# Prologue schedule of the AdaLN block kernel: weight-dequantisation steps re-interleaved with the first tile's scan, transpose and normalisation work, with the Pool engine's order matched to it

A Trainium2 kernel in raw Bass, reviewed for correctness before it was run.

## The reference

~~~python
import numpy as np
import jax
import jax.numpy as jnp
def _softmax(x, axis=-1):
    return jax.nn.softmax(x, axis=axis)
def _gelu(x):
    return jax.nn.gelu(x, approximate=True)
def _silu(x):
    return jax.nn.silu(x)
def _sigmoid(x):
    return jax.nn.sigmoid(x)
def _layernorm(x, axis=-1, eps=1e-05):
    m = jnp.mean(x, axis=axis, keepdims=True)
    v = jnp.var(x, axis=axis, keepdims=True)
    return (x - m) / jnp.sqrt(v + eps)
def _scatter_add(tgt, idx, src, axis=0):
    return tgt.at[idx].add(src)
def _segment_sum(src, seg, n):
    return jax.ops.segment_sum(src, seg, n)
kernel_name = 'mk_adaln_d1_jaxref_r4_ca555a'
def setup_inputs(seed: int=0):
    np.random.seed(seed)
    _w = jnp.asarray
    def _L0_attn_setup():
        import jax, jax.numpy as jnp
        import numpy as np
        B, T, D, R = (8, 512, 512, 4)
        key = jax.random.key(seed)
        ks = jax.random.split(key, 9)
        u = jax.random.normal(ks[0], (B, T, D), dtype=jnp.float32)
        a = 3.0 + 0.2 * jax.random.uniform(ks[1], (D,), dtype=jnp.float32)
        b = 0.02 * jax.random.normal(ks[2], (D,), dtype=jnp.float32)
        c = 0.02 * jax.random.normal(ks[3], (D,), dtype=jnp.float32)
        d = 0.02 * jax.random.normal(ks[4], (D,), dtype=jnp.float32)
        gate_w = jax.random.normal(ks[5], (D, D), dtype=jnp.float32) / np.float32(np.sqrt(D))
        gate_b = jnp.zeros((D,), dtype=jnp.float32)
        d_lr_u = 0.02 * jax.random.normal(ks[6], (D, R), dtype=jnp.float32)
        d_lr_v = 0.02 * jax.random.normal(ks[7], (R, D), dtype=jnp.float32)
        return {'u': u, 'a': a, 'b': b, 'c': c, 'd': d, 'gate_w': gate_w, 'gate_b': gate_b, 'd_lr_u': d_lr_u, 'd_lr_v': d_lr_v}
    _L0_attn_in = _L0_attn_setup()
    def _L0_ffn_setup():
        import jax, jax.numpy as jnp
        import numpy as np
        _FP4_LUT = jnp.array([0.0, 0.5, 1.0, 1.5, 2.0, 3.0, 4.0, 6.0, -0.0, -0.5, -1.0, -1.5, -2.0, -3.0, -4.0, -6.0], dtype=jnp.float32)
        GROUP_SIZE = 128
        EPS = 1e-06
        def _dequant_fp4(packed_i32, scales_f16, group_size):
            out_f, in_p = packed_i32.shape
            w = packed_i32.astype(jnp.uint32)
            shifts = jnp.arange(8, dtype=jnp.uint32) * 4
            nib = w[:, :, None] >> shifts & jnp.uint32(15)
            vals = _FP4_LUT[nib.astype(jnp.int32)].reshape(out_f, in_p * 8)
            s = scales_f16.astype(jnp.float32).T
            s_full = jnp.repeat(s, group_size, axis=1)
            return vals * s_full
        key = jax.random.key(seed)
        k1, k2, k3, k4, k5 = jax.random.split(key, 5)
        B, S, H, I = (4, 512, 512, 1408)
        x = jax.random.normal(k1, (B, S, H), dtype=jnp.float32)
        gate_up_packed = jax.random.randint(k2, (2 * I, H // 8), 0, 2147483647, dtype=jnp.int32)
        gate_up_scales = jax.random.uniform(k3, (H // GROUP_SIZE, 2 * I), dtype=jnp.float32).astype(jnp.float16)
        down_packed = jax.random.randint(k4, (H, I // 8), 0, 2147483647, dtype=jnp.int32)
        down_scales = jax.random.uniform(k5, (I // GROUP_SIZE, H), dtype=jnp.float32).astype(jnp.float16)
        return {'x': x, 'gate_up_packed': gate_up_packed, 'gate_up_scales': gate_up_scales, 'down_packed': down_packed, 'down_scales': down_scales}
    _L0_ffn_in = _L0_ffn_setup()
    _L0_c = _w((lambda *s: np.random.randn(*s).astype(np.float32) * 0.05)(4, 512))
    _L0_wmod = _w((lambda *s: np.random.randn(*s).astype(np.float32) * 0.05)(512, 6 * 512) * 512 ** (-0.5))
    _d = {'L0_attn_u': _L0_attn_in['u'], 'L0_attn_a': _L0_attn_in['a'], 'L0_attn_b': _L0_attn_in['b'], 'L0_attn_c': _L0_attn_in['c'], 'L0_attn_d': _L0_attn_in['d'], 'L0_attn_gate_w': _L0_attn_in['gate_w'], 'L0_attn_gate_b': _L0_attn_in['gate_b'], 'L0_attn_d_lr_u': _L0_attn_in['d_lr_u'], 'L0_attn_d_lr_v': _L0_attn_in['d_lr_v'], 'L0_ffn_gate_up_packed': _L0_ffn_in['gate_up_packed'], 'L0_ffn_gate_up_scales': _L0_ffn_in['gate_up_scales'], 'L0_ffn_down_packed': _L0_ffn_in['down_packed'], 'L0_ffn_down_scales': _L0_ffn_in['down_scales'], 'L0_c': _L0_c, 'L0_wmod': _L0_wmod}
    _x0 = _d['L0_attn_u']
    _d['L0_attn_u'] = jax.random.normal(jax.random.fold_in(jax.random.key(seed), 1), (4, 2048, 512), dtype=_x0.dtype)
    del _x0
    return _d
def reference(L0_attn_u, L0_attn_a, L0_attn_b, L0_attn_c, L0_attn_d, L0_attn_gate_w, L0_attn_gate_b, L0_attn_d_lr_u, L0_attn_d_lr_v, L0_ffn_gate_up_packed, L0_ffn_gate_up_scales, L0_ffn_down_packed, L0_ffn_down_scales, L0_c, L0_wmod):
    def _L0_attn_ref(u, a, b, c, d, gate_w, gate_b, d_lr_u, d_lr_v):
        import jax, jax.numpy as jnp
        import numpy as np
        B, T, D, R = (8, 512, 512, 4)
        Bs, Ts, Ds = u.shape
        rank = d_lr_u.shape[1]
        g = jax.nn.sigmoid(jnp.einsum('btd,ed->bte', u, gate_w) + gate_b)
        u_g = u * g
        aa = jnp.tanh(a)
        u_mean = jnp.mean(u_g, axis=1, keepdims=True)
        d_lr = u_mean @ d_lr_u @ d_lr_v / max(1.0, float(rank))
        d_eff = d + d_lr
        G = jnp.cumprod(jnp.broadcast_to(aa, (Ts, Ds)), axis=0)
        bu = b * u_g
        G_safe = G.at[0].set(jnp.maximum(G[0], 1e-06))
        z = bu / G_safe
        s = G * jnp.cumsum(z, axis=1)
        y = c * s + d_eff * u_g
        return y
    def _L0_ffn_ref(x, gate_up_packed, gate_up_scales, down_packed, down_scales):
        import jax, jax.numpy as jnp
        import numpy as np
        _FP4_LUT = jnp.array([0.0, 0.5, 1.0, 1.5, 2.0, 3.0, 4.0, 6.0, -0.0, -0.5, -1.0, -1.5, -2.0, -3.0, -4.0, -6.0], dtype=jnp.float32)
        GROUP_SIZE = 128
        EPS = 1e-06
        def _dequant_fp4(packed_i32, scales_f16, group_size):
            out_f, in_p = packed_i32.shape
            w = packed_i32.astype(jnp.uint32)
            shifts = jnp.arange(8, dtype=jnp.uint32) * 4
            nib = w[:, :, None] >> shifts & jnp.uint32(15)
            vals = _FP4_LUT[nib.astype(jnp.int32)].reshape(out_f, in_p * 8)
            s = scales_f16.astype(jnp.float32).T
            s_full = jnp.repeat(s, group_size, axis=1)
            return vals * s_full
        I = gate_up_packed.shape[0] // 2
        w_gu = _dequant_fp4(gate_up_packed, gate_up_scales, GROUP_SIZE)
        w_down = _dequant_fp4(down_packed, down_scales, GROUP_SIZE)
        gate_up = jnp.einsum('bsh,oh->bso', x, w_gu)
        gate, up = (gate_up[..., :I], gate_up[..., I:])
        h = jax.nn.silu(gate) * up
        y = jnp.einsum('bsi,hi->bsh', h, w_down)
        rms = jnp.sqrt(jnp.mean(y * y, axis=-1, keepdims=True) + EPS)
        return y / rms
    x = L0_attn_u
    mod = (_silu(L0_c) @ L0_wmod).reshape(L0_c.shape[0], 6, 1, -1)
    sa, ca, ga, sb, cb, gb = (mod[:, 0], mod[:, 1], mod[:, 2], mod[:, 3], mod[:, 4], mod[:, 5])
    ga = (2 * (ga >= 0) - 1) * jnp.maximum(jnp.abs(ga), 0.25)
    gb = (2 * (gb >= 0) - 1) * jnp.maximum(jnp.abs(gb), 0.25)
    h = _layernorm(x, axis=-1) * (1 + ca) + sa
    x = x + ga * _L0_attn_ref(h, L0_attn_a, L0_attn_b, L0_attn_c, L0_attn_d, L0_attn_gate_w, L0_attn_gate_b, L0_attn_d_lr_u, L0_attn_d_lr_v)
    h = _layernorm(x, axis=-1) * (1 + cb) + sb
    x = x + gb * _L0_ffn_ref(h, L0_ffn_gate_up_packed, L0_ffn_gate_up_scales, L0_ffn_down_packed, L0_ffn_down_scales)
    return x
_drawn_inputs = setup_inputs
def setup_inputs(seed=0):
    import zlib
    import numpy as np
    out = dict(_drawn_inputs(seed))
    spreads = {'L0_attn_gate_b': (0.0, 2.0)}
    factors = {'L0_attn_a': 8.0,
     'L0_attn_b': 8.0,
     'L0_attn_c': 8.0,
     'L0_attn_d': 8.0,
     'L0_attn_gate_w': 8.0,
     'L0_attn_d_lr_u': 64.0,
     'L0_attn_d_lr_v': 64.0}
    for name, (base, spread) in spreads.items():
        noise = np.random.default_rng([zlib.crc32(name.encode()), seed]).standard_normal(out[name].shape)
        drawn = base * np.exp(spread * noise) if base else spread * noise
        out[name] = jnp.asarray(drawn.astype(out[name].dtype))
    for name, factor in factors.items():
        out[name] = (out[name] * factor).astype(out[name].dtype)
    return out
~~~

## The kernel before

This version passed the check below.

Parts that the change does not touch are left out, as marked.

~~~python
import numpy as np
import concourse.bass as bass
from concourse import mybir
from contextlib import ExitStack
F32 = mybir.dt.float32
F32R = mybir.dt.float32r
F16 = mybir.dt.float16
I32 = mybir.dt.int32
ALU = mybir.AluOpType
ACT = mybir.ActivationFunctionType
P = 128
def adaln_block_kernel(nc, u, a, b, c, d, gate_w, gate_b, d_lr_u, d_lr_v,
                       gu_packed, gu_scales, dn_packed, dn_scales, cond, wmod, out):
    NB, T, D = u.shape
    HID = gu_packed.shape[0] // 2
    RANK = d_lr_u.shape[1]
    NMOD = wmod.shape[1] // D
    TOK = 512
    NSUB = TOK // P
    TPB = T // TOK
    DC = D // P
    NCH = HID // P
    WPG = P // 8
    SHIFT_UP = 2.0 ** 14
    LN_EPS = 1e-5
    RMS_EPS = 1e-6
    SA, CA, GA, SB, CB, GB = range(6)
    xv = u.rearrange("b (j s p) d -> (b j) s p d", p=P, s=NSUB)
    ov = out.rearrange("b (j s p) d -> (b j) s p d", p=P, s=NSUB)
    ug_dram = nc.dram_tensor("ug_scratch", [NB * TPB, P, DC, TOK], F32).ap()
    xn_dram = nc.dram_tensor("xnew_scratch", [NB * TPB, NSUB, P, D], F32).ap()
    gb_dram = nc.dram_tensor("gb_scratch", [NB, D], F32).ap()
    with ExitStack() as ctx:
        def sb(name, shape, dt, scope=ctx):
            return scope.enter_context(nc.sbuf_tensor(name, shape, dt))
        def pb(name):
            return ctx.enter_context(nc.psum_tensor(name, [P, 512], F32))
        def sem(name):
            return ctx.enter_context(nc.semaphore(name))
        W1 = sb("gu_w1", [P, DC, 2 * HID], F32R)
        W2 = sb("gu_w2", [P, DC, 2 * HID], F32R)
        WG = sb("gate_wT", [P, DC, D], F32)
# ... lines 43 to 63 left out
        rsP = sb("rsP", [P, 2, 2], F32)
        ssq = sb("ssq", [P, NSUB], F32)
        rms = sb("rms", [P, NSUB, 2], F32)
        consts = sb("consts", [P, 3], F32)
        k_pow = consts[:, 0:1]
# ... lines 69 to 95 left out
        S = sb("silu_up", [P, 2, TOK], F32)
# ... lines 97 to 104 left out
        ups = pb("up_ps")
        yps = [pb(f"y_ps{s}") for s in range(NSUB)]
        dq_banks = [ups] + yps[0:2]
        xT_banks = yps[2:4]
        NDQ = len(dq_banks)
        modps = gps
        S_ = {n: sem(n) for n in """
# ... lines 112 to 124 left out
        xab_in = [sem(f"xab_in{i}") for i in range(2)]
        xb_in = [sem(f"xb_in{i}") for i in range(2)]
        fin_in = [sem(f"fin_in{i}") for i in range(NSUB)]
        ug_out = [sem(f"ug_out{i}") for i in range(2)]
        ug_in = sem("ug_in")
        xn_out = [sem(f"xn_out{i}") for i in range(2)]
        y_out = [sem(f"y_out{i}") for i in range(NSUB)]
        START = 1
        STARTED = {"dve": [S_[k] for k in ("gs_ok", "h_ok", "y_used")],
                   "pool": [S_[k] for k in ("out_ok", "h2_ok")],
                   "pe": [S_[k] for k in ("y_mm", "d_mm")], "sp": y_out, "act": [S_["sq_ok"]]}
        def early_tile(m):
            return isinstance(m, int) and m < TPB
        def rows_of(m, s):
            return (xa_b if early_tile(m) and s >= 2 else xa)[:, s % 2, :]
        def hT_of(m):
            return chan_b if early_tile(m) and m % 2 else chan
        def rows_in(eng, m, s):
            if early_tile(m):
                eng.wait_ge((xab_in if s >= 2 else xa_in)[s % 2], 16 * m + 16)
            else:
                eng.wait_ge(xa_in[s % 2], 32 * m - 16 * TPB + 16 * (s // 2) + 16)
        GROUPS = [("gu", g, 1) for g in range(DC)] + [("dn", c_, min(4, NCH - c_)) for c_ in range(0, NCH, 4)]
        FIXES = 4
        UNITS = []
        for gi, (kind, c0, nc_) in enumerate(GROUPS):
            if kind == "gu":
                UNITS += [(gi, o, min(4, 2 * NCH - o), kind, c0, P * o) for o in range(0, 2 * NCH, 4)]
            else:
                UNITS += [(gi, c_, DC, kind, c0 + c_, 0) for c_ in range(nc_)]
        NU = len(UNITS)
        GROUP_END = [sum(1 for x in UNITS if x[0] <= gi) for gi in range(len(GROUPS))]
        def dq_blocks(uu):
            gi, b0, nb_, kind, ch, col = UNITS[uu]
            n_ = GROUPS[gi][2]
            v = nib[:, :].bitcast(F16)
            for i in range(nb_):
                blk = b0 + i if kind == "gu" else i * n_ + b0
                yield v[:, 2 * P * blk + 1:2 * P * (blk + 1):2]
        def dq_dst(uu, which):
            gi, b0, nb_, kind, ch, col = UNITS[uu]
            w = (W1, W2) if kind == "gu" else (V1, V2)
            return w[which][:, ch, col:col + P * nb_]
        MODS = [CA, SA, GA, GB, CB, SB]
        PROLOGUE = []
        todo = list(range(NU))
        def some(n_, may_unpack=True):
            steps = []
            while todo and len(steps) < n_:
                first = todo[0] == 0 or UNITS[todo[0]][0] != UNITS[todo[0] - 1][0]
                if first and ("unpack", UNITS[todo[0]][0]) not in PROLOGUE + steps:
                    if not may_unpack:
                        break
                    steps.append(("unpack", UNITS[todo[0]][0]))
                else:
                    steps.append(("dq", todo.pop(0)))
            return steps
        MOD_STEPS = {0: [("mod", 2)], 1: [("fix", 2), ("modT", 2)], 2: [("mod", 3)], 3: [("fix", 3), ("mod", 4)],
                     4: [("modT", 4), ("mod", 5)], 5: [("modT", 5)]}
        PROLOGUE += [("xT", 0, s) for s in range(NSUB)] + some(2)
        for m in range(TPB):
            for e in range(DC):
                if m + 1 < TPB and m:
                    PROLOGUE += [("xT", m + 1, e)]
                PROLOGUE += some(1)
                if m == 0 and e == 0:
                    PROLOGUE += [("norm", 1, 0)]
                if m == 0 and e == 2:
                    PROLOGUE += [("norm", 1, 1)]
                if e == 0 and 1 < m + 1 < TPB:
                    PROLOGUE += [("norm", m + 1, 1)]
                if e == DC - 1 and m + 2 < TPB:
                    PROLOGUE += [("norm", m + 2, 0)]
                PROLOGUE += [("gate", m, e)] + MOD_STEPS.get(DC * m + e, [])
                if m == 0:
                    PROLOGUE += [("xT", 1, e)]
                PROLOGUE += some(1, may_unpack=False)
        PROLOGUE += [("sum", 0)] + some(2) + [("deff", 0)]
        for e in range(DC):
            PROLOGUE += [("scan", e)] + some(1)
        PROLOGUE += [("yT", 0), ("yT", 1), ("yT", 2), ("hT2", 0), ("yT", 3), ("hT2", 1)] + some(1)
        PROLOGUE += [("hT2", 2), ("hT2", 3)] + some(NU)
        MOD_T = [0, 1] + [x[1] for x in PROLOGUE if x[0] == "modT"]
        A_ORDER = [("xT", 0), ("xT", 1), ("xT", 2), ("xT", 3), ("gate", 0), ("gate", 1), ("gate", 2), ("gate", 3)]
        P_ORDER = [("yT", 0), ("yT", 1), ("yT", 2), ("hT2", 0), ("yT", 3), ("hT2", 1), ("hT2", 2), ("hT2", 3)]
        def freed(eng, piece, m, r, bt):
            kind, s = piece
            if kind == "xT":
                eng.wait_ge(S_["hT_ok"], 4 * m + s + 1)
            elif kind == "gate":
                eng.wait_ge(S_["gate_sig"], 4 * m + s + 1)
            elif kind == "lr":
                eng.wait_ge(S_["lr_prod"], bt + 1)
            elif kind == "yT":
                eng.wait_ge(S_["x_new"], 4 * r + s + 1)
            else:
                eng.wait_ge(S_["x_next"], 4 * r + s + 1)
        class Banks:
            def __init__(self, banks=bank):
                self.hist, self.banks = [], banks
            def take(self, eng, piece, m=None, r=None, bt=None):
                if len(self.hist) >= 2:
                    freed(eng, *self.hist[-2])
                if piece[0] == "lr":
                    self.hist[-2] = (piece, m, r, bt)
                    return self.banks[0]
                self.hist.append((piece, m, r, bt))
                return self.banks[(len(self.hist) - 1) % 2]
        def bank_of(piece, j, with_a):
            order = {"xT": A_ORDER, "gate": A_ORDER, "lr": [piece]}.get(piece[0], P_ORDER)
            return bank[order.index(piece) % 2]
        block = ctx.enter_context(nc.Block())
        @block.sync
        def _(sp):
            for first in STARTED["sp"]:
                sp.sem_inc(first, START)
            wmv = wmod.rearrange("(k p) (i d) -> i p k d", p=P, d=D)
            def load_mod(t):
                if t >= 2:
                    sp.wait_ge(S_["mod_mm"], t - 1)
                sp.dma_start(wm[:, t % 2, :, :], wmv[MODS[t]]).then_inc(wm_in[t % 2], 16)
            def load_scales(gi):
                kind, c0, n_ = GROUPS[gi]
                if gi >= 2:
                    sp.wait_ge(S_["dq_raw"], GROUP_END[gi - 2])
                if kind == "gu":
                    src, size = gu_scales[c0:c0 + 1, :], 2 * HID
# ... lines 252 to 265 left out
            load_mod(1)
            for s in range(NSUB):
                load_x_attn(0, s)
            sp.dma_start(gwr[:, :, :], gate_w.rearrange("(c p) d -> p c d", p=P)).then_inc(S_["gw_in"], 16)
# ... lines 270 to 286 left out
            def load_ug(r, m):
                if m is not None:
                    sp.wait_ge(S_["ug_done"], 4 * m + 4)
                else:
# ... lines 291 to 293 left out
                sp.dma_start(chan[:, :, :], ug_dram[r, :, :, :]).then_inc(ug_in, 16)
            def load_x_prep(r, s, first):
                if s < 2:
                    if not first:
                        sp.wait_ge(S_["p_norm"], 4 * r)
                        sp.wait_ge(y_out[s], START + 16 * r - 16)
# ... lines 300 to 307 left out
            def load_x_final(n, s, r):
                if r is not None and s < 2:
                    sp.wait_ge(S_["p_norm"], 4 * r + s + 3)
                    sp.wait_ge(xn_out[s % 2], 32 * r + 32)
                elif r is not None:
                    sp.wait_ge(S_["hT2_mm"], 4 * r + s + 1)
                else:
# ... lines 315 to 317 left out
            def store_out(n, s):
                sp.wait_ge(S_["out_ok"], START + 4 * n + s + 1)
                sp.dma_start(ov[n, s, :, :], fin[s]).then_inc(y_out[s], 16)
            def prep(r, m, first=False):
                load_ug(r, m)
                load_x_prep(r, 0, first)
                load_x_prep(r, 1, first)
                for s in range(NSUB):
                    store_x_new(r, s)
                    if s < 2:
                        load_x_prep(r, s + 2, first)
            for item in PROLOGUE:
                kind, q = item[0], item[1]
                if kind == "xT" and q < TPB - 1:
                    load_x_attn(q + 1, item[2])
                if kind == "mod" and q < NMOD - 1:
                    load_mod(q + 1)
# ... lines 335 to 337 left out
                if kind == "gate":
                    store_ug(q, item[2])
                    if q == TPB - 1 and item[2] == 0:
                        load_ug(0, TPB - 2)
                if kind == "dq" and UNITS[q][1] == 0 and UNITS[q][0] + 1 < len(GROUPS) and UNITS[q][0] >= 1:
                    load_scales(UNITS[q][0] + 1)
                if kind == "sum":
                    load_x_prep(0, 0, True)
                    load_x_prep(0, 1, True)
            for s in range(NSUB):
                store_x_new(0, s)
                if s < 2:
                    load_x_prep(0, s + 2, True)
            def step(n, j, with_a, with_p):
                m, r = n + TPB, n + 1
                if j == 0:
                    if not isinstance(n, int) or n > 0:
                        sp.wait_ge(S_["out_ok"], START + 4 * n)
                    sp.wait_ge(S_["dq_w2"], NU)
                    sp.wait_ge(S_["gb_saved"], 16)
                    bt = n // TPB if isinstance(n, int) else (n_batch[0])
                    sp.dma_start(gbB[:, :], gb_dram[bt:bt + 1, :].broadcast_to([P, D]) if isinstance(bt, int)
                                 else gb_dram[bass.ds(bt, 1), :].broadcast_to([P, D])).then_inc(S_["gb_in"], 16)
                if with_a:
                    for s in range(NSUB):
                        load_x_attn(m, s)
                        if s == 1 and j:
                            for s_out in range(NSUB):
                                store_out(n - 1, s_out)
                    for e in range(DC):
                        store_ug(m, e)
                if with_p:
                    prep(r, m if with_a else None, first=False)
                for s in range(NSUB):
                    load_x_final(n, s, r if with_p else None)
                if not with_a or j == TPB - 1:
                    for s in range(NSUB):
                        store_out(n, s)
            n_batch = [None]
# ... lines 377 to 380 left out
            for j in range(TPB):
                step(TPB * (NB - 1) + j, j, False, j < TPB - 1)
            for s in range(NSUB):
                sp.wait_ge(y_out[s], START + 16 * NB * TPB)
            sp.wait_ge(S_["gb_saved"], 16)
# ... lines 386 to 389 left out
        def _(pool):
            for first in STARTED["pool"]:
                pool.sem_inc(first, START)
            nc.gpsimd.memset(ident[:, :], 0.0).then_inc(S_["const_ok"], 1)
            nc.gpsimd.memset(k_pow[:, :], -0.5).then_inc(S_["const_ok"], 1)
            nc.gpsimd.memset(k_eps[:, 0:1], LN_EPS).then_inc(S_["const_ok"], 1)
            nc.gpsimd.memset(k_eps[:, 1:2], RMS_EPS * SHIFT_UP ** -2).then_inc(S_["const_ok"], 1)
            pool.wait_ge(S_["const_ok"], 4)
            nc.gpsimd.affine_select(out=ident[:, :], in_=ident[:, :], compare_op=ALU.not_equal, fill=1.0,
                                    base=0, pattern=[[-1, P]], channel_multiplier=1).then_inc(S_["ident_ok"], 1)
            pool.wait_ge(S_["ident_ok"], 1)
            nc.gpsimd.tensor_copy(ident16[:, :], ident[:, :]).then_inc(S_["ident_ok"], 1)
            def rstd(mv, rs, s, got, mid, done, idx):
                pool.wait_ge(S_[got], idx + 1)
                nc.gpsimd.tensor_tensor(rs[:, s % 2, 0:1], mv[:, s % 2, 1:2], k_eps[:, 0:1],
                                        ALU.add).then_inc(S_[mid], 1)
                pool.wait_ge(S_[mid], idx + 1)
                nc.gpsimd.tensor_tensor(rs[:, s % 2, 1:2], rs[:, s % 2, 0:1], k_pow[:, :],
                                        ALU.pow).then_inc(S_[done], 1)
            def rstd_a(m, s):
                rstd(mvA, rsA, s, "a_mv", "a_eps", "a_rstd", 4 * m + s)
            def rstd_p(r, s):
                rstd(mvP, rsP, s, "p_mv", "p_eps", "p_rstd", 4 * r + s)
            def final(n):
                for s in range(NSUB):
                    pool.wait_ge(S_["sq_ok"], START + 4 * n + s + 1)
                    nc.gpsimd.tensor_tensor(rms[:, s, 0:1], ssq[:, s:s + 1], k_eps[:, 1:2],
                                            ALU.add).then_inc(S_["rms_a"], 1)
                    pool.wait_ge(S_["rms_a"], 4 * n + s + 1)
                    nc.gpsimd.tensor_tensor(rms[:, s, 1:2], rms[:, s, 0:1], k_pow[:, :],
                                            ALU.pow).then_inc(S_["rms_ok"], 1)
            def dq_low(uu):
                pool.wait_ge(S_["dq_w1"], uu + 1)
                nc.gpsimd.tensor_tensor(dq_dst(uu, 1), raw[:, uu % 2, 0:P * UNITS[uu][2]], dq_dst(uu, 0).bitcast(F32),
                                        ALU.subtract).then_inc(S_["dq_w2"], 1)
            def chunk_h2(n, i):
                q = NCH * n + i
                pool.wait_ge(S_["h1_ok"], q + 1)
                nc.gpsimd.tensor_tensor(H2[:, i % 2, :], S[:, i % 2, :], H1[:, i % 2, :].bitcast(F32),
                                        ALU.subtract).then_inc(S_["h2_ok"], 1)
            for s in range(NSUB):
                rstd_a(0, s)
            for item in PROLOGUE:
                kind, q = item[0], item[1]
                if kind == "norm":
                    rstd_a(q, 2 * item[2])
                    rstd_a(q, 2 * item[2] + 1)
                if kind == "dq":
                    dq_low(q)
                if kind == "yT":
                    rstd_p(0, q)
            def step(n, j, with_a, with_p):
                for i in range(NCH):
                    if with_a and i in (0, 1):
                        rstd_a(n + TPB, 2 * i)
                        rstd_a(n + TPB, 2 * i + 1)
                    chunk_h2(n, i)
                    if with_a and i == 0 and j:
                        add_out(n - 1, NSUB - 1)
                    if with_p:
                        for s in {7: (0, 1), 8: (2,), 9: (3,)}.get(i, ()):
                            rstd_p(n + 1, s)
                final(n)
                for s in range(NSUB if not with_a or j == TPB - 1 else NSUB - 1):
                    add_out(n, s)
            def add_out(n, s):
                pool.wait_ge(fin_in[s], 16 * n + 16)
                pool.wait_ge(S_["y_used"], START + 4 * n + s + 1)
                nc.gpsimd.tensor_tensor(fin[s], yo[s], fin[s], ALU.add).then_inc(S_["out_ok"], 1)
            with pool.Fori(0, NB - 1) as bt:
                for j in range(TPB):
                    step(TPB * bt + j, j, True, True)
            for j in range(TPB):
                step(TPB * (NB - 1) + j, j, False, j < TPB - 1)
        @block.scalar
        def _(act):
            for first in STARTED["act"]:
                act.sem_inc(first, START)
            def batch_cols(dst, rows, bt, done):
                for i, row in enumerate(rows):
                    src = modT[:, bass.ds(bt, 1), row, :] if not isinstance(bt, int) else modT[:, bt:bt + 1, row, :]
                    ins = nc.scalar.activation(dst[:, i:i + 1, :], src, ACT.Copy)
                ins.then_inc(S_[done], 1)
                act.wait_ge(S_[done], bt + 1)
            def x_evac(m, s, j, first_piece_wait):
                if j == 0 and s == 0:
                    batch_cols(modA, (SA, CA), bt_of(m), "modA_ok")
                act.wait_ge(S_["xT_mm"], 4 * m + s + 1)
                if s == 0 and first_piece_wait is not None:
                    act.wait_ge(S_["x2_ok"], first_piece_wait)
                if s == 0 and early_tile(m) and m >= 2:
                    act.wait_ge(S_["ug_done"], 4 * m - 4)
                src = xT_banks[s % 2] if early_tile(m) else bank_of(("xT", s), j, True)
                for c_ in range(DC):
                    ins = nc.scalar.activation(hT_of(m)[:, c_, P * s:P * (s + 1)], src[:, P * c_:P * (c_ + 1)],
                                               ACT.Identity, bias=modA[:, 0, c_:c_ + 1], scale=modA[:, 1, c_:c_ + 1])
# ... lines 486 to 499 left out
            def h_evac(r, s, j_r, ffn_before):
                if j_r == 0 and s == 0:
                    batch_cols(modP, (SB, CB), bt_of(r), "modP_ok")
                act.wait_ge(S_["hT2_mm"], 4 * r + s + 1)
                src = bank_of(("hT2", s), 0, True)
                for c_ in range(DC):
                    ins = nc.scalar.activation(chan[:, c_, P * s:P * (s + 1)], src[:, P * c_:P * (c_ + 1)],
# ... lines 507 to 529 left out
            def final(n):
                act.wait_ge(S_["h2_ok"], START + NCH * n + NCH - 1)
                for s in range(NSUB):
                    act.wait_ge(S_["y_mm"], START + 4 * n + s + 1)
                    if s:
# ... lines 535 to 559 left out
            def dq(uu):
# ... lines 561 to 565 left out
                act.wait_ge(S_["dq_raw"], uu + 1)
                nc.scalar.activation(dq_dst(uu, 0), raw[:, uu % 2, 0:P * UNITS[uu][2]],
                                     ACT.Copy).then_inc(S_["dq_w1"], 1)
            mod(0)
# ... lines 570 to 577 left out
            act.wait_ge(S_["modt_ok"], 2)
            for item in PROLOGUE:
                kind, q = item[0], item[1]
                if kind == "xT":
                    x_evac(q, item[2], q, None)
                elif kind == "gate":
                    gate_sig(q, item[2])
                elif kind == "dq":
                    dq(q)
                elif kind == "mod":
                    mod(q)
                elif kind == "modT":
                    mod_T(q)
                elif kind == "hT2":
                    if q == 0:
                        act.wait_ge(S_["modt_ok"], len(MOD_T))
                    h_evac(0, q, 0, False)
            act.wait_ge(S_["dq_w2"], NU)
            for c_ in range(DC):
                split_x(0, c_, False)
            def step(n, j, with_a, with_p):
                m, r = n + TPB, n + 1
# ... lines 600 to 620 left out
            for j in range(TPB):
                step(TPB * (NB - 1) + j, j, False, j < TPB - 1)
        @block.vector
        def _(dve):
            for first in STARTED["dve"]:
                dve.sem_inc(first, START)
            def norm_rows(m, h):
                s0 = 2 * h
# ... lines 629 to 646 left out
            def gated(m, e, j):
                k = 4 * m + e
                dve.wait_ge(S_["gate_sig"], k + 1)
                if e < 2:
                    if not (isinstance(m, int) and m == 0):
                        dve.wait_ge(ug_out[e % 2], 32 * m)
                    if not isinstance(m, int):
                        dve.wait_ge(S_["out_ok"], START + 4 * (m - TPB))
                else:
# ... lines 656 to 662 left out
            def new_coef(bt):
# ... lines 664 to 670 left out
                nc.vector.scalar_tensor_tensor(out=deff[:, :], in0=dlr[:, :],
                                               scalar=1.0 / (T * max(1.0, float(RANK))), in1=vec[:, 3, :],
                                               op0=ALU.mult, op1=ALU.add).then_inc(S_["d_eff"], 1)
                ga = modT[:, bt, GA, :] if isinstance(bt, int) else \
                    modT[:, bass.ds(bt, 1), GA, :].rearrange("p o c -> p (o c)")
                nc.vector.tensor_tensor(coef[:, 0, :], bc_[:, :], ga, ALU.mult).then_inc(S_["d_tmp"], 1)
                dve.wait_ge(S_["d_eff"], bt + 1)
                nc.vector.tensor_tensor(coef[:, 1, :], deff[:, :], ga, ALU.mult).then_inc(S_["coef_ok"], 1)
            def scan(r, e, j):
                k = 4 * r + e
                if e == 0:
# ... lines 682 to 685 left out
                if e < 2:
                    if not (isinstance(r, int) and r == 0):
                        dve.wait_ge(S_["hT2_mm"], 4 * r)
                        dve.wait_ge(y_out[2 + e], START + 16 * (r - 1))
# ... lines 690 to 693 left out
                if j == 0:
# ... lines 695 to 698 left out
                    nc.vector.tensor_tensor_scan(st[:, 1:TOK], aa[:, e:e + 1].broadcast_to([P, TOK - 1]),
                                                 chan[:, e, 1:TOK], st[:, 0:1], ALU.mult, ALU.add
                                                 ).then_inc(S_["p_scan"], 1)
                else:
                    dve.wait_ge(S_["carry_ok"], 4 * (r - 1) + e + 1)
                    nc.vector.tensor_tensor_scan(st, aa[:, e:e + 1].broadcast_to([P, TOK]), chan[:, e, :],
                                                 carry[:, e:e + 1], ALU.mult, ALU.add).then_inc(S_["p_scan"], 1)
                dve.wait_ge(S_["p_scan"], k + 1)
                nc.vector.tensor_copy(carry[:, e:e + 1], st[:, TOK - 1:TOK]).then_inc(S_["carry_ok"], 1)
# ... lines 708 to 710 left out
                nc.vector.scalar_tensor_tensor(out=chan[:, e, :], in0=st, scalar=coef[:, 0, e:e + 1],
                                               in1=chan[:, e, :], op0=ALU.mult, op1=ALU.add
                                               ).then_inc(S_["yT_ok"], 1)
            def scan_floor(r, e):
# ... lines 715 to 717 left out
            def add_x(r, s, after=None):
                k = 4 * r + s
                dve.wait_ge(S_["yT_mm"], k + 1)
                dve.wait_ge(xb_in[s % 2], 32 * r + 16 * (s // 2) + 16)
                if after is not None:
                    dve.wait_ge(S_["p_stat"], 4 * r + after + 1)
                nc.vector.tensor_tensor(xb[:, s % 2, :], bank_of(("yT", s), 0, True)[:, :], xb[:, s % 2, :],
                                        ALU.add).then_inc(S_["x_new"], 1)
                if after is not None:
                    aggr_p(r, after)
                dve.wait_ge(S_["x_new"], k + 1)
                if not (isinstance(r, int) and k < 2):
                    dve.wait_ge(S_["p_mv"], k - 1)
                    dve.wait_ge(S_["p_norm"], k - 1)
# ... lines 732 to 734 left out
            def norm_p(r, s, after=None):
# ... lines 736 to 739 left out
                else:
                    dve.wait_ge(S_["hT2_mm"], k - 1)
                if after is not None:
                    dve.wait_ge(S_["p_stat"], 4 * r + after + 1)
                dst = two[:, s % 2, :].rearrange("p (g j w) -> p g w j", j=8, w=WPG)
                src = xb[:, s % 2, :].rearrange("p (g w j) -> p g w j", j=8, w=WPG)
                nc.vector.tensor_scalar(dst, src, mvP[:, s % 2, 0:1], rsP[:, s % 2, 1:2],
                                        ALU.subtract, ALU.mult).then_inc(S_["p_norm"], 1)
                if after is not None:
                    aggr_p(r, after)
            def split_x(r, c_):
# ... lines 751 to 753 left out
            def chunk_h(n, i, between=None):
# ... lines 755 to 757 left out
                nc.vector.scalar_tensor_tensor(out=s_, in0=gps[:, :], scalar=SHIFT_UP, in1=s_,
                                               op0=ALU.mult, op1=ALU.mult).then_inc(S_["gs_ok"], 1)
                if between is not None:
                    between()
                dve.wait_ge(S_["u_mm"], q + 1)
# ... lines 763 to 827 left out
            def dq(uu):
                gi, b0, nb_, kind, ch, col = UNITS[uu]
                if uu >= 2:
                    dve.wait_ge(S_["dq_w2"], uu - 1)
# ... lines 832 to 842 left out
            cur["which"] = "p"
            for item in PROLOGUE:
                kind, q = item[0], item[1]
                if kind == "norm":
                    norm_rows(q, item[2])
                elif kind == "gate":
                    gated(q, item[2], q)
                elif kind == "unpack":
                    dq_unpack(q)
                elif kind == "dq":
# ... lines 853 to 857 left out
                elif kind == "deff":
                    dve.wait_ge(S_["modt_ok"], len(MOD_T))
                    new_coef(0)
                elif kind == "scan":
                    scan(0, q, 0)
                elif kind == "yT":
                    if q == 2:
                        norm_p(0, 0, after=1)
                    if q == 3:
                        norm_p(0, 1, after=2)
                    add_x(0, q, after={1: 0}.get(q))
                elif item == ("hT2", 1):
                    norm_p(0, 2, after=3)
                    norm_p(0, 3)
            for c_ in range(DC):
                split_x(0, c_)
            def step(n, j, bt, with_a, with_p):
                m, r = n + TPB, n + 1
                cur["bt_p"] = bt + 1 if j == TPB - 1 else bt
                for i in range(NCH):
                    if i == 0 and j:
                        chunk_h(n, i, between=lambda: final(n - 1, bt, (NSUB - 1,)))
                    else:
                        chunk_h(n, i)
# ... lines 882 to 891 left out
                    if with_p:
                        turns = {5: (0,), 6: (1, 2, 3)} if j == TPB - 1 else {5: (0, 1), 6: (2, 3)}
                        for e in turns.get(i, ()):
                            scan(r, e, (j + 1) % TPB)
                        if i == 7:
                            add_x(r, 0)
# ... lines 898 to 906 left out
                if with_p:
                    for c_ in range(DC):
                        split_x(r, c_)
                final(n, bt, range(NSUB if j == TPB - 1 else NSUB - 1))
            with dve.Fori(0, NB - 1) as bt:
                for j in range(TPB):
                    step(TPB * bt + j, j, bt, True, True)
            for j in range(TPB):
                step(TPB * (NB - 1) + j, j, NB - 1, False, j < TPB - 1)
        @block.tensor
        def _(pe):
            for first in STARTED["pe"]:
                pe.sem_inc(first, START)
            def attn_T(bk, m, s):
                dst = bk.take(pe, ("xT", s), m=m)
# ... lines 922 to 939 left out
            def y_T(bk, r, s):
                dst = bk.take(pe, ("yT", s), r=r)
                pe.wait_ge(S_["yT_ok"], 4 * r + 4)
                for e in range(DC):
                    ins = nc.tensor.transpose(dst[:, P * e:P * (e + 1)], chan[:, e, P * s:P * (s + 1)], ident[:, :])
                ins.then_inc(S_["yT_mm"], 1)
            def h_T(bk, r, s):
                dst = bk.take(pe, ("hT2", s), r=r)
                pe.wait_ge(S_["p_norm"], 4 * r + s + 1)
                for c_ in range(DC):
                    ins = nc.tensor.transpose(dst[:, P * c_:P * (c_ + 1)], two[:, s % 2, P * c_:P * (c_ + 1)], ident[:, :])
                ins.then_inc(S_["hT2_mm"], 1)
            def piece(bk, p, n, bt):
# ... lines 953 to 957 left out
                elif kind == "lr":
                    low_rank(bk, bt + 1)
                elif kind == "yT":
                    y_T(bk, n + 1, s)
                else:
                    h_T(bk, n + 1, s)
            def project(dst, col, n, first, done):
                for k in range(DC):
                    if first:
                        pe.wait_ge(S_["x1_ok"], 4 * n + k + 1)
                    for w in (W1, W2):
                        nc.tensor.matmul(dst[:, :], w[:, k, col:col + P], X1[:, k, :],
                                         start=(k == 0 and w is W1), stop=False)
                for k in range(DC):
                    if first:
                        pe.wait_ge(S_["x2_ok"], 4 * n + k + 1)
                    ins = nc.tensor.matmul(dst[:, :], W1[:, k, col:col + P], X2[:, k, :],
                                           start=False, stop=(k == DC - 1))
                ins.then_inc(S_[done], 1)
            def down(n, i):
                q = NCH * n + i
                pe.wait_ge(S_["h1_ok"], q + 1)
                if i == 0:
                    pe.wait_ge(S_["y_used"], START + 4 * n)
                for s in range(NSUB):
                    for v in (V1, V2):
                        nc.tensor.matmul(yps[s][:, :], H1[:, i % 2, P * s:P * (s + 1)], v[:, i, :],
                                         start=(i == 0 and v is V1), stop=False)
                pe.wait_ge(S_["h2_ok"], START + q + 1)
                for s in range(NSUB):
                    ins = nc.tensor.matmul(yps[s][:, :], H2[:, i % 2, P * s:P * (s + 1)], V1[:, i, :],
                                           start=False, stop=(i == NCH - 1))
                    if i == NCH - 1:
                        ins.then_inc(S_["y_mm"], 1)
# ... lines 992 to 1033 left out
            def dq(uu):
                gi, b0, nb_, kind, ch, col = UNITS[uu]
                if uu >= NDQ:
                    pe.wait_ge(S_["dq_raw"], uu - NDQ + 1)
# ... lines 1038 to 1042 left out
            bk, bk_xT = Banks(), Banks(xT_banks)
            for item in PROLOGUE:
                kind, q = item[0], item[1]
                if kind == "xT":
                    attn_T(bk_xT, q, item[2])
                elif kind == "gate":
                    gate(bk, q, item[2])
                elif kind == "dq":
                    dq(q)
# ... lines 1052 to 1055 left out
                elif kind == "deff":
                    pe.wait_ge(S_["lr_in"], 16 * (1 + DC))
                    low_rank(bk, 0)
                elif kind == "yT":
                    y_T(bk, 0, q)
                elif kind == "hT2":
                    h_T(bk, 0, q)
            pe.wait_ge(S_["dq_w2"], NU)
            SLOT = {1: [("xT", 0), ("xT", 1)], 2: [("xT", 2), ("xT", 3)], 3: [("gate", 0), ("gate", 1)],
                    4: [("gate", 2), ("gate", 3)], 5: [("lr", 0)],
                    7: [("yT", 0), ("yT", 1)], 8: [("yT", 2), ("hT2", 0)], 9: [("yT", 3), ("hT2", 1)],
                    10: [("hT2", 2), ("hT2", 3)]}
            def wanted(p, j, with_a, with_p):
                kind = p[0]
# ... lines 1070 to 1089 left out
            with pe.Fori(0, NB - 1) as bt:
                bk.hist = [(("hT2", 2), None, TPB * bt, None), (("hT2", 3), None, TPB * bt, None)]
                for j in range(TPB):
                    step(bk, TPB * bt + j, j, bt, True, True)
            bk = Banks()
            bk.hist = [(("hT2", 2), None, TPB * (NB - 1), None), (("hT2", 3), None, TPB * (NB - 1), None)]
            for j in range(TPB):
                step(bk, TPB * (NB - 1) + j, j, NB - 1, False, j < TPB - 1)
_INS = ['L0_attn_u', 'L0_attn_a', 'L0_attn_b', 'L0_attn_c', 'L0_attn_d', 'L0_attn_gate_w', 'L0_attn_gate_b',
        'L0_attn_d_lr_u', 'L0_attn_d_lr_v', 'L0_ffn_gate_up_packed', 'L0_ffn_gate_up_scales',
        'L0_ffn_down_packed', 'L0_ffn_down_scales', 'L0_c', 'L0_wmod']
def kernel(**inputs):
# ... lines 1102 to 1104 left out
    from concourse.bass_utils import run_bass_kernel_spmd as _run
    nc = _bacc.Bacc("TRN2", target_bir_lowering=False, num_devices=1)
    arrays, args = {}, []
    for name in _INS:
        a = _np.ascontiguousarray(inputs[name])
        arrays[f"in_{name}_dram"] = a
        args.append(nc.dram_tensor(f"in_{name}_dram", a.shape, _mybir.dt.from_np(a.dtype), kind="ExternalInput").ap())
    shape = tuple(inputs['L0_attn_u'].shape)
    args.append(nc.dram_tensor("out_0_dram", shape, _mybir.dt.from_np(_np.dtype('float32')), kind="ExternalOutput").ap())
# ... lines 1114 to 1117 left out
~~~

## The change

The prologue walks one shared list of steps on every engine, and this version redistributes the last FP4 dequantisation steps within that list. The four scans now run without an unpack between them. The remaining unpack and dequantisation units fill the gaps between the `yT` and `hT2` steps, where engines would otherwise wait on one another. A set named `unpacked` replaces the search of `PROLOGUE`, so several `some()` calls can stand in one expression. The Pool engine computes each reciprocal deviation one step later, next to the step where its statistics are produced.

~~~diff
--- before.py
+++ after.py
@@ -166,16 +166,17 @@
             w = (W1, W2) if kind == "gu" else (V1, V2)
             return w[which][:, ch, col:col + P * nb_]
         MODS = [CA, SA, GA, GB, CB, SB]
         PROLOGUE = []
-        todo = list(range(NU))
+        todo, unpacked = list(range(NU)), set()
         def some(n_, may_unpack=True):
             steps = []
             while todo and len(steps) < n_:
                 first = todo[0] == 0 or UNITS[todo[0]][0] != UNITS[todo[0] - 1][0]
-                if first and ("unpack", UNITS[todo[0]][0]) not in PROLOGUE + steps:
+                if first and UNITS[todo[0]][0] not in unpacked:
                     if not may_unpack:
                         break
+                    unpacked.add(UNITS[todo[0]][0])
                     steps.append(("unpack", UNITS[todo[0]][0]))
                 else:
                     steps.append(("dq", todo.pop(0)))
             return steps
@@ -200,11 +201,11 @@
                     PROLOGUE += [("xT", 1, e)]
                 PROLOGUE += some(1, may_unpack=False)
         PROLOGUE += [("sum", 0)] + some(2) + [("deff", 0)]
         for e in range(DC):
-            PROLOGUE += [("scan", e)] + some(1)
-        PROLOGUE += [("yT", 0), ("yT", 1), ("yT", 2), ("hT2", 0), ("yT", 3), ("hT2", 1)] + some(1)
-        PROLOGUE += [("hT2", 2), ("hT2", 3)] + some(NU)
+            PROLOGUE += [("scan", e)] + some(1, may_unpack=False)
+        PROLOGUE += [("yT", 0), ("yT", 1)] + some(1) + [("yT", 2)] + some(1) + [("hT2", 0), ("yT", 3)]
+        PROLOGUE += some(2) + [("hT2", 1)] + some(1) + [("hT2", 2)] + some(1) + [("hT2", 3)] + some(2 * NU)
         MOD_T = [0, 1] + [x[1] for x in PROLOGUE if x[0] == "modT"]
         A_ORDER = [("xT", 0), ("xT", 1), ("xT", 2), ("xT", 3), ("gate", 0), ("gate", 1), ("gate", 2), ("gate", 3)]
         P_ORDER = [("yT", 0), ("yT", 1), ("yT", 2), ("hT2", 0), ("yT", 3), ("hT2", 1), ("hT2", 2), ("hT2", 3)]
         def freed(eng, piece, m, r, bt):
@@ -435,10 +436,12 @@
                     rstd_a(q, 2 * item[2])
                     rstd_a(q, 2 * item[2] + 1)
                 if kind == "dq":
                     dq_low(q)
-                if kind == "yT":
-                    rstd_p(0, q)
+                if kind == "yT" and q:
+                    rstd_p(0, q - 1)
+                if item == ("hT2", 1):
+                    rstd_p(0, NSUB - 1)
             def step(n, j, with_a, with_p):
                 for i in range(NCH):
                     if with_a and i in (0, 1):
                         rstd_a(n + TPB, 2 * i)
~~~

## The check

The check is the build for the chip, then a run in the instruction-level simulator with its race detector on. The run must end, and the outputs must be finite and agree with the reference within bounds. The ways it can end:

A. it passes
B. a data race: two accesses to the same memory (SBUF, PSUM or DRAM) that nothing orders, a PSUM bank conflict among them
C. a semaphore race: a wait that different increments can meet, or an increment or clear that is not ordered with a wait and can change what the wait sees
D. deadlock or hang: instructions wait on each other for ever, whether the build finds the cycle, the simulator stops, or the run times out
E. NaN or inf turns up in an output or on the way
F. wrong values: finite, but they differ from the reference by more than the check allows
G. a read of memory that was never written or still holds another tile's data, or an access out of bounds
H. the build refuses the kernel: no space, an operand or instruction that the hardware rules do not allow, or a check of the builder such as low-precision accumulation
I. the chip stops the program with an error

## The review, before the run

**The list, worked out.** DC=4, NCH=11 and TPB=4, so there are seven groups, NU=35 and `GROUP_END` = 6, 12, 18, 24, 28, 32, 35. The gate loop ends after dq24 in both versions, and `sum` takes dq25 and dq26. The new tail is: scan0, dq27, scan1, scan2, scan3, yT0, yT1, unpack5, yT2, dq28, hT2-0, yT3, dq29, dq30, hT2-1, dq31, hT2-2, unpack6, hT2-3, dq32 to dq34. Every unit appears once and in order, and each unpack precedes its group. `unpacked.add` runs inside `some`, so several calls in one expression cannot emit an unpack twice.

**Deadlock, the main risk.** Each engine follows the same list, so it suffices that every wait points to an earlier step or runs acyclically inside one step.
- Pool yT1 runs `rstd_p(0, 0)`, which needs `p_mv` 1. DVE supplies it in `add_x(0, 1, after=0)` at yT1.
- DVE yT2 runs `norm_p(0, 0, after=1)` and aggregates row 1. Pool yT2 then runs `rstd_p(0, 1)`.
- DVE yT3 runs `norm_p(0, 1, after=2)`, and Pool yT3 runs `rstd_p(0, 2)`.
- At hT2-1, DVE runs `norm_p(0, 2, after=3)`, Pool runs `rstd_p(0, NSUB - 1)`, and DVE then runs `norm_p(0, 3)`. That last call also needs `hT2_mm` 2. PE reaches it with `p_norm` 2 and `x_next` 1, both earlier.
- Pool makes exactly four `rstd_p` calls, for rows 0 to 3 in order, so the `idx + 1` counts still hold.

**Dequantisation chain across the new gaps.** DVE dq30 waits for `dq_w2` 29, which is Pool's dq28. That needs ACT's dq28, which stands before `h_evac(0, 0)`. DVE dq31 waits for 30, which is dq29 on ACT after `h_evac(0, 0)`. That evacuation needs PE hT2-0 and `p_norm` 1, both earlier. PE dq uses `dq_raw` at `uu - NDQ + 1`, always an earlier step.

**SP.** Its order is unchanged. dq28 triggers `load_scales(6)`, which waits for `dq_raw` 28, reached at DVE dq27 near scan0. The row stores and `load_x_prep(0, 2)` follow, so yT2 is not starved. dq32 triggers no load because group 7 does not exist.

**PSUM.** Dequantisation uses `[ups] + yps[0:2]`; `yT` and `hT2` use the `bank` pair. The order of `take` calls on `bk` is unchanged, so the parities in `P_ORDER` match. No bank is shared between the two.

**Row buffers.** The DVE order of `add_x`, `norm_p` and `aggr_p` is as before, so `xb`, `mvP`, `rsP` and `two` keep their waits (`p_mv`, `p_norm`, `hT2_mm`). `h_evac` still writes `chan` only after `hT2_mm`, by which point PE has read the same columns in the `yT` step.

**Same-engine hazards among scans.** Scans 1, 2 and 3 now run back to back. The steady loop already runs them so in `{5: (0,), 6: (1, 2, 3)}`, also on the `j == 0` branch, and that passed. dq27 still separates scan0 from scan1.

**raw, nib and scales.** `raw` is guarded by `dq_w2 >= uu - 1`. In both versions each unpack follows the DVE dq of the previous group's last unit. The scale buffers are guarded by `dq_raw`.

**After the prologue.** PE and ACT still wait for `dq_w2` to reach NU before the main loop, and SP inside it, before its load of `gbB`; DVE is reached through its cross-engine waits. Numerics and semaphore totals are unchanged.

**Least trust.** The body of `dq_unpack` is not shown. Before, unpack6 came after dq31, which PE ran after hT2-3. Now PE's hT2-2 and hT2-3 may still be reading `two` while unpack6 runs. This would matter only if the unpack used `two` or `xb` as scratch. `xb` already held loaded rows at the old unpack5, and the visible code reads only `nib` from the unpack, so overlap is unlikely.

A 88%, B 4%, C 1%, D 4%, E 0.5%, F 1%, G 0.5%, H 0.5%, I 0.5%.

Forecast: A

## The result

The version passed the check.

## An earlier try

An earlier version of this change failed with a data race:

~~~text
RaceCondition: Single-core race (core 0)
READ(nib) without proper synchronization with prior op WRITE(nib) which is DVE instruction #195, but this READ is only synchronized with DVE instructions through #193.
Prior Instruction I-3918 : DVE TensorScalarPtr wait:S[dq_mm]>=28 out=[dt.int32@nib_set:[[2816, 128], [128, 16], [1, 16]]] in=[dt.int32@dn_words_set+64:[[704, 128], [176, 4], [1, 64]], 28, 3] op0=AluOpType.logical_shift_left reverse0=False op1=AluOpType.arith_shift_right reverse1=False apply_transpose=False is_tensor_scalar_addr=False is_scalar_tensor_tensor=False is_tensor_tensor_scan=False negate_second_output=False 
Current Instruction I-6186 :  PE Matmult wait:S[dq_nib]>=6 out=[dt.float16@y_ps0_set:[[1024, 128], [1, 128]]] in=[dt.float16@ident16_set:[[128, 128], [1, 128]], dt.float16@nib_set+1:[[5632, 128], [2, 128]]] start_tensor_calc=True stop_tensor_calc=True is_transpose=True tile_size=(128, 128) tile_position=(0, 0) 
~~~

From that version to this one:

~~~diff
--- before.py
+++ after.py
@@ -161,26 +161,27 @@
             for i in range(nb_):
                 blk = b0 + i if kind == "gu" else i * n_ + b0
                 yield v[:, 2 * P * blk + 1:2 * P * (blk + 1):2]
         def dq_dst(uu, which):
             gi, b0, nb_, kind, ch, col = UNITS[uu]
             w = (W1, W2) if kind == "gu" else (V1, V2)
             return w[which][:, ch, col:col + P * nb_]
         MODS = [CA, SA, GA, GB, CB, SB]
         PROLOGUE = []
-        todo = list(range(NU))
+        todo, unpacked = list(range(NU)), set()
         def some(n_, may_unpack=True):
             steps = []
             while todo and len(steps) < n_:
                 first = todo[0] == 0 or UNITS[todo[0]][0] != UNITS[todo[0] - 1][0]
-                if first and ("unpack", UNITS[todo[0]][0]) not in PROLOGUE + steps:
+                if first and UNITS[todo[0]][0] not in unpacked:
                     if not may_unpack:
                         break
+                    unpacked.add(UNITS[todo[0]][0])
                     steps.append(("unpack", UNITS[todo[0]][0]))
                 else:
                     steps.append(("dq", todo.pop(0)))
             return steps
         MOD_STEPS = {0: [("mod", 2)], 1: [("fix", 2), ("modT", 2)], 2: [("mod", 3)], 3: [("fix", 3), ("mod", 4)],
                      4: [("modT", 4), ("mod", 5)], 5: [("modT", 5)]}
         PROLOGUE += [("xT", 0, s) for s in range(NSUB)] + some(2)
         for m in range(TPB):
             for e in range(DC):
~~~

## Which parts matter

Each of these was run through the same check:

- the change without its part at lines 175 to 178 (from `if first and ("unpack", UNITS[todo[0]][0]) not in PROLOGUE + steps:`) of the kernel before: failed with a data race ("RaceCondition: Single-core race (core 0) / READ(nib) without proper synchronization with prior op WRITE(nib) which is DVE instruction #195, but this READ is only synchronized with DVE instructions through #193. / Prior Instruction I-3918 : DVE TensorScalarPtr wait:S[dq_mm]>=28 out=[dt.int32@nib_set:[[2816, 128], [128, 16], [1, 16]]] in=[dt.int32@dn_words_set+64:[[704, 128], [176, 4], [1, 64]], 28, 3] op0=AluOpType.logical_shift_left reverse0=False op1=AluOpType.arith_shift_right reverse1=False apply_transpose=False is_tensor_scalar_addr=False is_scalar_t")
- the change without its part at lines 204 to 206 (from `PROLOGUE += [("scan", e)] + some(1)`) of the kernel before: passed the check

## Why

**One unpack per group.** In `PROLOGUE += a + some(1) + b + some(1)`, Python evaluates the whole right-hand side before extending the list. The old test, `("unpack", UNITS[todo[0]][0]) not in PROLOGUE + steps`, therefore cannot see what an earlier `some` in the same statement returned. The passing version asks `UNITS[todo[0]][0] not in unpacked`, and `unpacked.add(...)` runs inside the call.

The old test with the new list can be counted out. Before the yT line, `todo[0]` is 28, the first unit of group 5. The first `some(1)` returns unpack5 and leaves 28 in place. The second `some(1)` sees the unextended `PROLOGUE` and returns unpack5 again. The list becomes yT0, yT1, unpack5, yT2, unpack5, hT2-0, yT3, dq28, and so on.

The race report fits this:
- The write reads `dn_words_set+64`. Group 5 starts at chunk 4, and 4 × 16 words is 64.
- Its wait, `S[dq_mm]>=28`, is the end of group 4, already reached when the second copy runs.
- The read goes to `y_ps0_set`. dq28 uses bank 28 % 3 = 1 of `[ups] + yps[0:2]`, and `nib_set+1` is its block 0.
- It waits `S[dq_nib]>=6`, a count the first copy alone meets.

Before dq28, PE's newest tie to DVE is its `take` for yT3, which waits for yT2's `x_new` 3. If the rest of `add_x` is one instruction, that gives #193, then #194, then the second copy's first write at #195, as reported.

Two runs decide this point. The earlier try differs from the passing version only in this bookkeeping, and it raced. The run without the part at lines 175 to 178 gave the same report, as far as it is printed.

**The Pool order.** Pool now runs `rstd_p(0, q - 1)` at yT q, for q from 1 to 3, and row 3 at `("hT2", 1)`. The new list reads yT3, dq29, dq30, hT2-1. With the old `rstd_p(0, q)`, Pool at yT3 would wait for `p_mv` 4. DVE gives that in `norm_p(0, 2, after=3)` at hT2-1, behind its own dq30. DVE's dq30 waits on `dq_w2` through `dve.wait_ge(S_["dq_w2"], uu - 1)`, that is 29. Increment 29 is Pool's dq28, which stands before yT3, so the printed waits close no cycle there (not run). Pool would hold dq29 back until DVE reaches hT2-1. Nothing shown proves that the hunk is needed for correctness. In the new order Pool needs only `p_mv` 3 at yT3, which DVE gives at its own yT3.

**Run without lines 204 to 206.** It keeps the old list with the set and the new Pool order, and it passed. So those two parts also hold with the old list. The new list with the old test raced in both runs.

**Reuse of nib.** The report shows that unpack5's write carries `S[dq_mm]>=28`. PE has finished all of group 4's transposes before `nib` is overwritten. One unpack per group then keeps each `dq_nib` count tied to one unpack into `nib`.

**Banks.** The order of `take` calls on `bk` is unchanged, so the waits in `freed` pair with the same pieces. Dequantisation stays in its own three banks.

**Not settled.** No run has the new list with the old Pool order. With the doubled unpack, `dq_nib` would also run one ahead for group 6; the detector stopped before that. No timing is shown, so the evidence does not say whether the new order is faster.

## On a chip

The pass covers the modelled ordering and values; nothing shown ran on a chip or measured time. The Trainium skill's "PSUM — Partial Sum Buffer" page says a collision of two engines in one bank and quadrant raises a hardware error, so a chip run would test the separation of the dequantisation banks from the transpose pair, which here rests on the code and the detector.

## The review in hindsight

The forecast was right, and its list of the new tail agrees with a recount. The deciding sentence was "`unpacked.add` runs inside `some`, so several calls in one expression cannot emit an unpack twice." The earlier try and the run without that part failed on exactly this point.

The review also closed the second danger by following Pool and DVE step by step through yT1 to hT2-1. It did not try the old Pool order against the new list. Its own count, that DVE's dq30 needs Pool's dq28, shows no cycle at dq30 there either.

The place it trusted least was unpack6 beside PE's reads of `two`. The race detector found no conflict there.

## What to carry to other kernels

When a program builds its own instruction schedule, write out the generated list and check that each producer step appears exactly once. A helper that tests the list being extended does not see its siblings in the same `+=` expression. A doubled producer is dangerous where consumers wait with `>=`: the first copy meets the wait and the second can overwrite the buffer during the read.
